# A change to a kernel

A Trainium2 kernel in raw Bass. Each change is traced through the code before it is run; then its result is given, and at the end why.

## The inputs

From the reference program:

~~~python
kernel_name = 'mk_seq_postln_d1_jaxref_r4_fd86f1'
_drawn_inputs = setup_inputs
def setup_inputs(seed: int=0):
    np.random.seed(seed)
    _w = jnp.asarray
    def _L0_attn_setup():
        import math
        import jax, jax.numpy as jnp
        import numpy as np
        N_HEADS = 16
        D_EMBED = 256
        key = jax.random.key(seed)
        ks = jax.random.split(key, 5)
        b, l, d = (2, 512, D_EMBED)
        return {'x': jax.random.normal(ks[0], (b, l, d), dtype=jnp.float32), 'w_in': jax.random.normal(ks[1], (3 * d, d), dtype=jnp.float32) * 0.02, 'b_in': jax.random.normal(ks[2], (3 * d,), dtype=jnp.float32) * 0.02, 'w_out': jax.random.normal(ks[3], (d, d), dtype=jnp.float32) * 0.02, 'b_out': jax.random.normal(ks[4], (d,), dtype=jnp.float32) * 0.02}
    _L0_attn_in = _L0_attn_setup()
    def _L0_ffn_setup():
        import jax, jax.numpy as jnp
        import numpy as np
        N_HEAD = 16
        N_ACTIVE = 4
        D_MODEL = 256
        D_ATTN = 64
        B = 4
        S = 512
        key = jax.random.key(seed)
        ks = jax.random.split(key, 6)
        sc = 1.0 / np.sqrt(D_MODEL).astype(np.float32)
        return {'x': jax.random.normal(ks[0], (B, S, D_MODEL), jnp.float32), 'Wq': jax.random.normal(ks[1], (D_MODEL, N_HEAD * D_ATTN), jnp.float32) * sc, 'bq': jnp.zeros((N_HEAD * D_ATTN,), jnp.float32), 'Wk': jax.random.normal(ks[2], (D_MODEL, N_HEAD * D_ATTN), jnp.float32) * sc, 'bk': jnp.zeros((N_HEAD * D_ATTN,), jnp.float32), 'Wv': jax.random.normal(ks[3], (D_MODEL, N_HEAD * D_ATTN), jnp.float32) * sc, 'bv': jnp.zeros((N_HEAD * D_ATTN,), jnp.float32), 'Wr': jax.random.normal(ks[4], (D_MODEL, N_HEAD), jnp.float32) * sc, 'br': jnp.zeros((N_HEAD,), jnp.float32), 'Wo': jax.random.normal(ks[5], (N_ACTIVE * D_ATTN, D_MODEL), jnp.float32) * (1.0 / np.sqrt(N_ACTIVE * D_ATTN).astype(np.float32)), 'bo': jnp.zeros((D_MODEL,), jnp.float32)}
    _L0_ffn_in = _L0_ffn_setup()
    _d = {'L0_attn_x': _L0_attn_in['x'], 'L0_attn_w_in': _L0_attn_in['w_in'], 'L0_attn_b_in': _L0_attn_in['b_in'], 'L0_attn_w_out': _L0_attn_in['w_out'], 'L0_attn_b_out': _L0_attn_in['b_out'], 'L0_ffn_Wq': _L0_ffn_in['Wq'], 'L0_ffn_bq': _L0_ffn_in['bq'], 'L0_ffn_Wk': _L0_ffn_in['Wk'], 'L0_ffn_bk': _L0_ffn_in['bk'], 'L0_ffn_Wv': _L0_ffn_in['Wv'], 'L0_ffn_bv': _L0_ffn_in['bv'], 'L0_ffn_Wr': _L0_ffn_in['Wr'], 'L0_ffn_br': _L0_ffn_in['br'], 'L0_ffn_Wo': _L0_ffn_in['Wo'], 'L0_ffn_bo': _L0_ffn_in['bo']}
    _x0 = _d['L0_attn_x']
    _d['L0_attn_x'] = jax.random.normal(jax.random.fold_in(jax.random.key(seed), 1), (4, 2048, 256), dtype=_x0.dtype)
    del _x0
    return _d
def setup_inputs(seed=0):
    import zlib
    import numpy as np
    out = dict(_drawn_inputs(seed))
    spreads = {'L0_ffn_bq': (0.0, 0.8),
     'L0_ffn_bk': (0.0, 0.8),
     'L0_ffn_bv': (0.0, 0.1),
     'L0_ffn_br': (0.0, 0.1),
     'L0_ffn_bo': (0.0, 0.1)}
    factors = {'L0_attn_b_in': 5.613}
    for name, (base, spread) in spreads.items():
        noise = np.random.default_rng([zlib.crc32(name.encode()), seed]).standard_normal(out[name].shape)
        drawn = base * np.exp(spread * noise) if base else spread * noise
        out[name] = jnp.asarray(drawn.astype(out[name].dtype))
    for name, factor in factors.items():
        out[name] = (out[name] * factor).astype(out[name].dtype)
    return out
~~~

## The kernel

This version passes the check below. Parts that the changes do not touch are left out, as marked.

~~~python
import concourse.bass as bass
from concourse import mybir
from contextlib import ExitStack
F32 = mybir.dt.float32
BF16 = mybir.dt.bfloat16
U32 = mybir.dt.uint32
I32 = mybir.dt.int32
ALU = mybir.AluOpType
ACT = mybir.ActivationFunctionType
AX = mybir.AxisListType
ds = bass.ds
P = 128
B, L, D = 4, 2048, 256
NT = L // P
KC = D // P
CH = 512
NCH = L // CH
TPC = CH // P
AH, AD = 16, D // 16
GH = P // AD
FH, FD = 4, 64
NR = 16
LV = 3
Q_LEVEL = (0, 0, 0, 1, 1, 2)
K_LEVEL = (0, 1, 2, 0, 1, 0)
SK = len(Q_LEVEL) * AD
TILE = 1024
HALF = L // TILE
EPS = 1e-5
SLOTS = 3
A_SLOTS = 4
UNITS = 4
CREDIT = A_SLOTS
def schedule(mode):
    pe, act, dve = [], [], []
    units = range(2 * UNITS)
    if mode == "A":
        pe = [("A", u, i) for u in units for i in range(8)]
        return pe, pe, pe
    if mode == "AF":
        for u in units:
            A = lambda *i: [("A", u, n) for n in i]
            proj = u % UNITS == 0
            F, T = [("F", u, 0), ("F", u, 1)], [("T", u, 0), ("T", u, 1)]
            P0, P1 = [("P", u, 0)] * proj, [("P", u, 1)] * proj
            pe += A(0) + P0 + F + A(1, 2) + P1 + T + A(3, 4, 5) + [("PV", u, 0)] + A(6, 7) + [("PV", u, 1)]
            act += A(0) + F + A(1, 2) + T + A(3, 4) + [("W", u, 0)] + A(5, 6, 7)
            dve += A(0) + P0 + F + A(1, 2) + P1 + A(3, 4, 5, 6, 7) + [("O", u, 0)]
        return pe, act, dve
    F = lambda u, n: [("F", u, n)] * (u < 2 * UNITS)
    W = lambda u: [("W", u, 0)] * (u < 2 * UNITS)
    P = lambda u, n: [("P", u, n)] * (u % UNITS == 0)
    pe += F(0, 0) + F(0, 1)
    act += F(0, 0) + F(0, 1) + W(0)
    dve += F(0, 0) + F(0, 1)
    for u in units:
        pe += F(u + 1, 0) + [("T", u, 0)] + P(u, 0) + F(u + 1, 1) + [("T", u, 1)] + P(u, 1) \
            + [("PV", u, 0), ("PV", u, 1)]
        act += [("T", u, 0)] + F(u + 1, 0) + [("T", u, 1)] + F(u + 1, 1) + W(u + 1)
        dve += F(u + 1, 0) + P(u, 0) + F(u + 1, 1) + P(u, 1) + [("O", u, 0)]
    return pe, act, dve
def slot_of(mode, tile, n):
    if mode == "F":
        return {"F": tile[2], "T": 2}[tile[0]]
    return n % (A_SLOTS if mode == "A" else SLOTS)
def build(nc, x, w_in, b_in, w_out, b_out, wq, bq, wk, bk, wv, bv, wr, br, wo, bo, out):
    ctx = ExitStack()
    with ctx:
        sb = lambda name, shape, dt=F32: ctx.enter_context(nc.sbuf_tensor(name, shape, dt))
        sem = lambda name: ctx.enter_context(nc.semaphore(name))
        ctx.enter_context(nc.allow_non_contiguous_dma(reason="bias columns"))
        x1_dram = nc.dram_tensor("x1_rows", [NT, P, D], F32).ap()
        ident = sb("ident", [P, P])
        w_inT = sb("w_inT", [P, KC, 3 * D])
        w_outT = sb("w_outT", [P, KC, D])
        wo_sb = sb("wo_sb", [P, KC, D])
        wr_sb = sb("wr_sb", [P, KC, NR])
        b_in_rows = sb("b_in_rows", [P, 3 * D])
        b_out_rows = sb("b_out_rows", [P, D])
        bo_rows = sb("bo_rows", [P, D])
        br_row = sb("br_row", [1, NR])
        qk_bias = sb("qk_bias", [P, 4])
        wv_sel = sb("wv_sel", [P, KC, FH * FD])
        bv_sel = sb("bv_sel", [P, FH * FD])
        wqk_sel = sb("wqk_sel", [P, KC, 2, 2 * FD])
        bqk_sel = sb("bqk_sel", [P, 2])
        one = sb("one", [1, 1])
        split = sb("split", [P, 2, 2, LV, L], BF16)
        stack = sb("stack", [P, 2, 2, L], BF16)
# ... lines 90 to 92 left out
        fk = fk_mem[:, :].bitcast(BF16).rearrange("p (a s l) -> p a s l", a=2, s=2)
        rows_q = fq_mem[:, 0:NT * D].rearrange("p (t d) -> p t d", t=NT)
        rows_k = fk_mem[:, :].rearrange("p (t d) -> p t d", t=NT)
        stats32 = fq_mem[:, NT * D:NT * D + 6 * NT * AH].rearrange("p (s n) -> p s n", s=6)
        vals = sb("vals", [P, NT, FH, FD + 1])
        x1T = sb("x1T", [P, KC, L])
        fo = sb("fo", [P, NT, FH * FD])
        shared = sb("shared", [P, 2 * L])
        probs = shared[:, 0:L]
        probsT = shared[:, L:2 * L].rearrange("p (f k) -> p f k", f=HALF)
        y = shared[:, :].rearrange("p (t d) -> p t d", t=NT)
        qk32 = shared[:, 0:L].rearrange("p (s n) -> p s n", s=4)
        rest32 = shared[:, L:2 * L].rearrange("p (s n) -> p s n", s=4)
# ... lines 106 to 113 left out
        frest = buf_b[:, :].rearrange("p (s n) -> p s n", s=2)
        fmid = buf_c[:, 0:CH // 2].bitcast(BF16)
        nmax = sb("nmax", [P, HALF, NT, AH])
        esum = sb("esum", [P, HALF, NT, AH])
        att = sb("att", [P, NT, AH])
        fmin = sb("fmin", [P, 2, HALF])
        fnmax = sb("fnmax", [P, 2])
        fweight = sb("fweight", [P, 2, HALF])
        fsum = sb("fsum", [P, FD + 1])
        frec = sb("frec", [P, 1])
        mv = sb("mv", [P, NT, 2])
        st = sb("st", [P, TPC, 6])
        mv_chunk = sb("mv_chunk", [P, TPC, 2])
        var = sb("var", [P, NT])
        rstd = sb("rstd", [P, NT])
        newt = sb("newt", [P, NT])
        xsum = sb("xsum", [P, KC])
        xsums = sb("xsums", [P, KC, NCH])
# ... lines 132 to 134 left out
        ps = ctx.enter_context(nc.psum_tensor("ps", [P, 8, CH], F32))
        O_BANK, FP_BANK = 6, 7
        bank = lambda n: ps[:, n, :]
        bank_rows = lambda n: ps[:, n, :].rearrange("p (t d) -> p t d", d=D)
        const_in = sem("const_in")
        const_made = sem("const_made")
# ... lines 141 to 151 left out
        stack_in = [sem("stack_in_even"), sem("stack_in_odd")]
        filled = sem("filled")
        min_ready = sem("min_ready")
        low_ready = sem("low_ready")
        w_ready = sem("w_ready")
        tile_read = sem("tile_read")
        pv_done = sem("pv_done")
        o_read = sem("o_read")
        comb = sem("comb")
# ... lines 161 to 180 left out
        wv_in = sem("wv_in")
        fv_ready = sem("fv_ready")
        fv_read = sem("fv_read")
        fpw_in = sem("fpw_in")
        fp_ready = sem("fp_ready")
        fp_read = sem("fp_read")
        split_act = sem("split_act")
        split_dve = sem("split_dve")
        fsp = sem("fsp")
        N_BODY = 2 * UNITS
        BODIES = FH * 2
        Q_STEPS = K_STEPS = 4
        LN_STEPS, BN_STEPS = 6, 3
        COMB_STEPS = 6
        ROUTE_STEPS = 11
        N_CONST = 8
        HEAD_DMAS = 12
        SEL_DMAS = 8
        SPLIT_ACT, SPLIT_DVE = 4, 2
        PROJ = (FH + 1) * NCH
        class Phase:
            def __init__(self, mode):
                self.mode = mode
                self.pe, self.act, self.dve = schedule(mode)
                self.fills = [t for t in self.pe if t[0] in "AFT"]
                self.reads = [t for t in self.act if t[0] in "AFT"]
                self.tiles = len(self.fills)
                self.mins = [t for t in self.dve if t[0] in "AF"]
                self.slot = {t: slot_of(mode, t, n) for n, t in enumerate(self.fills)}
                self.fill_no = {t: n + 1 for n, t in enumerate(self.fills)}
                self.read_no = {t: n + 1 for n, t in enumerate(self.reads)}
                self.min_no = {t: n + 1 for n, t in enumerate(self.mins)}
            def before(self, tile):
                n = self.fill_no[tile] - 1
                for j in range(n - 1, -1, -1):
                    if self.slot[self.fills[j]] == self.slot[tile]:
                        return self.read_no[self.fills[j]]
                return max(self.read_no[t] for t in self.fills if self.slot[t] == self.slot[tile]) - self.tiles
        PA, PAF, PF = Phase("A"), Phase("AF"), Phase("F")
        def filled_before(b):
            return 0 if b is None else BODIES * (PA.tiles + PAF.tiles * b)
        def mins_before(b):
            return 0 if b is None else BODIES * (len(PA.mins) + len(PAF.mins) * b)
        H = P // 2
        q32, k32, q_rest, k_rest = f32s[:, 0, :], f32s[:, 1, :], frest[:, 0, :], frest[:, 1, :]
        def q_to(i, c, par=0):
            return fq[:, par, i, ds(c * CH, CH)]
        def k_to(i, c, par=0):
            return fk[:, par, i, ds(c * CH, CH)]
        def flat(ap):
            return ap.rearrange("p a n -> p (a n)")
        def ring(slot):
            return flat(ps[:, 2 * slot:2 * slot + 2, :])
        def next_batches(eng, step):
            with eng.Fori(0, B - 1) as b:
                step(b, PAF)
            step(B - 1, PF)
        block = ctx.enter_context(nc.Block())
        @block.sync
        def _(sp):
            row = lambda v: v.rearrange("(a n) -> a n", a=1)
            sp.dma_start(w_rows, w_in.rearrange("(t p) d -> p t d", p=P)).then_inc(const_in, 16)
            sp.dma_start(w_out_rows, w_out.rearrange("(t p) d -> p t d", p=P)).then_inc(const_in, 16)
# ... lines 244 to 251 left out
            def load_rows(dst, src, done, free):
                with sp.Fori(0, NCH) as c:
                    for what, count in free:
                        sp.wait_ge(what, count)
                    sp.dma_start(dst[:, ds(c * TPC, TPC), :], src(c).rearrange("t p d -> p t d")).then_inc(done, 16)
            x_chunk = lambda b: lambda c: x_rows[ds((b * NCH + c) * TPC, TPC), :, :]
            def stack_heads(b, before, tiles, load_head=None):
                with sp.Fori(0, 2) as hh:
                    sp.wait_ge(q_split, (b + 1) * NCH * Q_STEPS)
                    sp.wait_ge(k_split, (b + 1) * NCH * K_STEPS)
                    for r in range(GH):
                        sp.wait_ge(filled, before + (hh * (GH - 1) * tiles if r == 0 else (hh * GH + r - 1) * tiles))
                        for side, levels in ((0, Q_LEVEL), (1, K_LEVEL)):
                            for g, lv in enumerate(levels):
                                sp.dma_start(stack[g * AD:(g + 1) * AD, r % 2, side, :],
                                             flat(split[r * AD:(r + 1) * AD, side, ds(hh, 1), lv, :])
                                             ).then_inc(stack_in[r % 2], 16)
                        if load_head and r % UNITS == 0:
                            load_head(hh * 2 + r // UNITS + 1)
            load_rows(rows_k, x_chunk(0), x_in, ())
            load_rows(rows_q, x_chunk(0), mid_in, ())
            stack_heads(0, 0, PA.tiles // 2)
            def step(b, phase):
                if phase is PAF:
                    load_rows(rows_k, x_chunk(b + 1), x_in,
                              ((y_ready, b * 2 * NCH), (x_tr, (b * 2 + 1) * NCH)))
                with sp.Fori(0, NCH) as c:
                    sp.wait_ge(n_ready, (b * 2 * NCH + c + 1) * TPC)
                    sp.dma_start(x1_dram[ds(c * TPC, TPC), :, :].rearrange("t p d -> p t d"),
                                 y[:, ds(c * TPC, TPC), :]).then_inc(n_out, 16)
                with sp.Fori(0, FH) as h:
                    sp.wait_ge(rt, (b + 1) * ROUTE_STEPS)
                    i = sp.value_load(head_i[0:1, ds(h % FH, 1)], min_val=0, max_val=NR - 1)
                    sp.dma_start(wv_sel[:, :, ds(h * FD, FD)],
                                 wv[:, ds(i * FD, FD)].rearrange("(c p) n -> p c n", p=P)).then_inc(wv_in, 16)
                    sp.dma_start(bv_sel[:, ds(h * FD, FD)],
                                 bv[ds(i * FD, FD)].partition_broadcast(P)).then_inc(wv_in, 16)
                def load_head(hh):
                    done = (b * PROJ + hh * NCH) * 2
                    i = sp.value_load(head_i[0:1, ds(hh % FH, 1)], min_val=0, max_val=NR - 1)
                    sp.wait_ge(fp_ready, done)
                    sp.wait_ge(fp_read, done)
                    for s, (w, bias) in enumerate(((wq, bq), (wk, bk))):
                        for twice in range(2):
                            sp.dma_start(wqk_sel[:, :, s, twice * FD:(twice + 1) * FD],
                                         w[:, ds(i * FD, FD)].rearrange("(c p) n -> p c n", p=P)).then_inc(fpw_in, 16)
                            sp.dma_start(bqk_sel[twice * FD:(twice + 1) * FD, s:s + 1],
                                         bias[ds(i * FD, FD)].rearrange("(p a) -> p a", a=1)).then_inc(fpw_in, 16)
# ... lines 300 to 315 left out
        def _(pool):
            pool.memset(ident[:, :], 0.0).then_inc(const_made, 1)
            pool.memset(one[:, :], 1.0).then_inc(const_made, 1)
            pool.memset(vals[:, :, :, FD:FD + 1], 1.0).then_inc(const_made, 1)
# ... lines 320 to 322 left out
            def split_keys(b):
                with pool.Fori(0, NCH) as c:
                    k = b * NCH + c
                    level = lambda lv: split[:, 1, :, lv, ds(c * CH, CH)]
                    keys, rest = qk32[:, 2:4, :], rest32[:, 2:4, :]
                    pool.wait_ge(k_split, k * K_STEPS + 1)
                    pool.tensor_tensor(rest, keys, level(0), ALU.subtract).then_inc(k_split, 1)
                    pool.wait_ge(k_split, k * K_STEPS + 3)
                    pool.tensor_tensor(level(2), rest, level(1), ALU.subtract).then_inc(k_split, 1)
            split_keys(0)
            def step(b, phase):
# ... lines 334 to 340 left out
                def split_head(hh, par):
                    with pool.Fori(0, NCH) as c:
                        k = b * PROJ + hh * NCH + c
                        H = P // 2
# ... lines 345 to 348 left out
                        qr, kr = (lambda r: frest[r[0]:r[1], 0, :]), (lambda r: frest[r[0]:r[1], 1, :])
                        pool.wait_ge(fp_read, k * 2 + 2)
                        pool.wait_ge(filled, filled_before(b) + (hh - 1) * 2 * phase.tiles)
                        pool.tensor_copy(q_to(0, every), q32(every))
                        pool.drain()
# ... lines 354 to 372 left out
                        pool.drain()
                with pool.Fori(0, FH) as h:
                    split_head(h + 1, (h + 1) % 2)
                with pool.Fori(0, NCH) as c:
# ... lines 377 to 382 left out
        def _(pe):
            pe.wait_ge(const_made, 4)
            pe.wait_ge(const_in, 16 * N_CONST)
            for cc in range(KC):
                for t in range(6):
                    col = cc * 2 * CH + t * P
                    pe.transpose(ps[:, col // CH, col % CH:col % CH + P],
                                 w_rows[:, t, cc * P:(cc + 1) * P], ident[:, :])
                for t in range(KC):
                    last = pe.transpose(ps[:, 4 + cc, t * P:(t + 1) * P],
                                        w_out_rows[:, t, cc * P:(cc + 1) * P], ident[:, :])
            last.then_inc(wT_ready, 1)
            pe.wait_ge(wT_read, 1)
            for s in range(4):
                last = pe.matmul(ps[:, 6, s:s + 1], buf_c[0:1, s * P:(s + 1) * P], one[:, :],
                                 start=True, stop=True)
            last.then_inc(wT_ready, 1)
            pe.wait_ge(wT_read, 2)
            def project_rows(done, rowsT, w, bank0):
                for t in range(TPC):
                    for cc in range(KC):
                        last = pe.matmul(ps[:, bank0 + t // 2, (t % 2) * D:(t % 2 + 1) * D],
                                         rowsT[:, cc, t * P:(t + 1) * P], w[:, cc, :],
                                         start=(cc == 0), stop=(cc == KC - 1))
                last.then_inc(done, 1)
            def transpose_chunk(done, rows, c, bank0):
                for cc in range(KC):
                    for t in range(TPC):
                        last = pe.transpose(ps[:, bank0 + cc, t * P:(t + 1) * P],
                                            rows[:, c * TPC + t, cc * P:(cc + 1) * P], ident[:, :])
                last.then_inc(done, 1)
            def queries_keys(b, free, router=None):
                def transpose_x(c):
                    pe.wait_ge(xT_ready, b * 2 * NCH + c)
                    transpose_chunk(x_tr, rows_k, c, 0)
# ... lines 418 to 422 left out
                if router:
                    router()
                for c in range(NCH):
                    k = b * NCH + c
                    pe.wait_ge(xT_ready, b * 2 * NCH + c + 1)
                    pe.wait_ge(q32_ready, k)
                    pe.wait_ge(k32_ready, k * 2)
                    for s in range(4):
                        for cc in range(KC):
                            last = pe.matmul(bank(2 + s), w_inT[:, cc, s * P:(s + 1) * P], xT[c % 2][:, cc, :],
                                             start=(cc == 0), stop=(cc == KC - 1))
                        last.then_inc(qk_ready, 1)
                    if c + 2 < NCH:
                        transpose_x(c + 2)
            def scores(phase, b, h, qp):
                it = h * 2 + qp
                ab = 0 if b is None else b + 1
                start = filled_before(b) + CREDIT + it * phase.tiles
                if phase is not PF:
                    pe.wait_ge(q32_ready, (ab + 1) * NCH)
                    pe.wait_ge(k32_ready, (ab + 1) * NCH * 2)
                if phase is not PA:
                    pe.wait_ge(fv_read, (b + 1) * NCH)
                    pe.wait_ge(fsp, b * PROJ + (h + 1) * NCH)
                for tile in phase.pe:
                    kind, u, n = tile
                    par, jj = u // UNITS, u % UNITS
                    if kind == "PV":
                        pe.wait_ge(tile_read, start + phase.read_no["T", u, n])
                        if n == 0:
                            pe.wait_ge(o_read, b * FH * NT + it * N_BODY + u)
                        for kt in range(NT // 2):
                            last = pe.matmul(
                                ps[:, O_BANK, n * (FD + 1):(n + 1) * (FD + 1)], probsT[:, n, kt * P:(kt + 1) * P],
                                flat(vals[:, n * (NT // 2) + kt, ds(h, 1), :]),
                                start=(kt == 0), stop=(kt == NT // 2 - 1))
                        last.then_inc(pv_done, 1)
                        continue
                    if kind == "P":
                        project_chunk(b, h + 1, qp * 2 + par, n)
                        continue
                    slot = phase.slot[tile]
                    pe.wait_ge(tile_read, start + phase.before(tile))
                    if kind == "T":
                        pe.wait_ge(tile_read, start + phase.read_no["F", u, n])
                    if kind == "A" and n == jj == 0:
                        pe.wait_ge(stack_in[par], (ab * BODIES + it + 1) * HEAD_DMAS * 16)
                    for j in range(2):
                        dst = 2 * slot + j
                        if kind == "A":
                            t, col = TPC * jj + n // HALF, (n % HALF) * TILE + j * CH
                            last = pe.matmul(bank(dst), stack[0:SK, par, 0, t * P:(t + 1) * P],
                                             stack[0:SK, par, 1, col:col + CH], start=True, stop=True)
                        elif kind == "F":
                            col = n * TILE + j * CH
                            for s in range(3):
                                last = pe.matmul(bank(dst), flat(fq[:, ds(h % 2, 1), s, ds(qp * TILE + u * P, P)]),
                                                 flat(fk[:, ds(h % 2, 1), s // 2, col:col + CH]),
                                                 start=(s == 0), stop=(s == 2))
                        else:
                            col = n * TILE + j * CH
                            for kt in range(TPC):
                                last = pe.transpose(ps[:, dst, kt * P:(kt + 1) * P],
                                                    probs[:, col + kt * P:col + (kt + 1) * P], ident[:, :])
                    last.then_inc(filled, 1)
            def project_chunk(b, hh, c, s):
                k = b * PROJ + hh * NCH + c
                pe.wait_ge(fpw_in, (b * (FH + 1) + hh + 1) * SEL_DMAS * 16)
                pe.wait_ge(fp_read, k * 2 + s)
                for cc in range(KC):
                    last = pe.matmul(bank(FP_BANK), wqk_sel[:, cc, s, :], x1T[:, cc, ds(c * CH, CH)],
                                     start=(cc == 0), stop=(cc == KC - 1))
                last.then_inc(fp_ready, 1)
            queries_keys(0, ())
            with pe.Fori(0, FH) as h:
                with pe.Fori(0, 2) as qp:
                    scores(PA, None, h, qp)
            def step(b, phase):
                def transpose_x(c):
                    pe.wait_ge(xT_ready, (b * 2 + 1) * NCH + c)
                    transpose_chunk(x_tr, rows_q, c, 0)
                def output(c):
                    pe.wait_ge(o1T_ready, b * 2 * NCH + c + 1)
                    pe.wait_ge(y_ready, b * 2 * NCH + c)
                    project_rows(yp_ready, oT, w_outT, 6)
                pe.wait_ge(mid_in, (b + 1) * NCH * 16)
                pe.wait_ge(tile_read, filled_before(b) + CREDIT)
                transpose_x(0)
                transpose_x(1)
                for c in range(NCH):
                    pe.wait_ge(xT_ready, (b * 2 + 1) * NCH + c + 1)
                    pe.wait_ge(v_read, b * NCH + c)
                    project_rows(v_ready, xT[c % 2], w_inT[:, :, 2 * D:3 * D], 2)
# ... lines 516 to 521 left out
                    transpose_chunk(o1_tr, fo, c, 4)
                output(NCH - 1)
                for c in range(NCH):
                    pe.wait_ge(n_ready, (b * 2 * NCH + c + 1) * TPC)
                    if c >= 2:
                        pe.wait_ge(x1T_ready, b * NCH + c - 1)
                    transpose_chunk(x1_tr, y, c, 2 * (c % 2))
                def router():
                    pe.wait_ge(rt, b * ROUTE_STEPS + 1)
                    for cc in range(KC):
                        last = pe.matmul(ps[0:1, 6, 0:NR], xsum[:, cc:cc + 1], wr_sb[:, cc, :],
                                         start=(cc == 0), stop=(cc == KC - 1))
                    last.then_inc(rt_mm, 1)
                if phase is PAF:
                    queries_keys(b + 1, ((x1T_ready, (b + 1) * NCH),), router)
                else:
                    router()
                pe.wait_ge(wv_in, (b + 1) * 2 * FH * 16)
                if phase is PAF:
                    pe.wait_ge(q32_ready, (b + 2) * NCH)
                    pe.wait_ge(k32_ready, (b + 2) * NCH * 2)
                for c in range(NCH):
                    if c >= 2:
                        pe.wait_ge(fv_read, b * NCH + c - 1)
                    project_chunk(b, 0, c, 0)
                    project_rows(fv_ready, x1T[:, :, c * CH:(c + 1) * CH], wv_sel, 2 + 2 * (c % 2))
                    project_chunk(b, 0, c, 1)
                with pe.Fori(0, FH) as h:
                    with pe.Fori(0, 2) as qp:
                        scores(phase, b, h, qp)
                k = (b * 2 + 1) * NCH
                def transpose_fo(c):
                    if c >= 2:
                        pe.wait_ge(o1T_ready, k + c - 1)
                    transpose_chunk(o1_tr, fo, c, 2 * (c % 2))
                pe.wait_ge(tile_read, filled_before(b) + CREDIT + BODIES * phase.tiles)
                pe.wait_ge(o_read, (b + 1) * FH * NT)
                transpose_fo(0)
                transpose_fo(1)
                for c in range(NCH):
                    pe.wait_ge(o1T_ready, k + c + 1)
                    pe.wait_ge(fp_read, (b + 1) * PROJ * 2)
                    if c >= 2:
                        pe.wait_ge(y_ready, k + c - 1)
                    project_rows(yp_ready, xT[c % 2], wo_sb, 4 + 2 * (c % 2))
                    if c + 2 < NCH:
                        transpose_fo(c + 2)
            next_batches(pe, step)
        @block.scalar
        def _(act):
            act.wait_ge(const_made, 4)
            act.activation(frec[0:1, :], one[:, :], ACT.Copy).then_inc(tile_read, CREDIT)
            def chunk_copy(done, dst, src_bank):
                act.activation(dst, ps[:, src_bank:src_bank + 2, :], ACT.Copy).then_inc(done, 1)
            def keys(b, free, router=None):
                def copy_x(c):
                    act.wait_ge(x_tr, b * 2 * NCH + c + 1)
                    if c >= 2:
                        act.wait_ge(qk_ready, (b * NCH + c - 1) * 4)
                    chunk_copy(xT_ready, xT[c % 2], 0)
# ... lines 582 to 588 left out
                for c in range(NCH):
                    k = b * NCH + c
                    level = lambda lv: split[:, 1, :, lv, c * CH:(c + 1) * CH]
                    act.wait_ge(k_split, k * K_STEPS)
                    for s in (2, 3):
                        act.wait_ge(qk_ready, k * 4 + s + 1)
                        act.activation(qk32[:, s, :], bank(2 + s), ACT.Identity,
                                       bias=qk_bias[:, s:s + 1]).then_inc(k32_ready, 1)
                    act.wait_ge(k32_ready, k * 2 + 2)
                    act.activation(level(0), qk32[:, 2:4, :], ACT.Copy).then_inc(k_split, 1)
                    if c + 2 < NCH:
                        copy_x(c + 2)
                    act.wait_ge(k_split, k * K_STEPS + 2)
                    act.activation(level(1), rest32[:, 2:4, :], ACT.Copy).then_inc(k_split, 1)
            def exps(phase, b, h, qp):
                it = h * 2 + qp
                start = filled_before(b) + it * phase.tiles
                mins = mins_before(b) + it * len(phase.mins)
                for tile in phase.act:
                    kind, u, n = tile
                    par, jj = u // UNITS, u % UNITS
                    if kind == "W":
                        act.wait_ge(low_ready, b * FH * NT + it * N_BODY + u + 1)
                        act.activation(fweight[:, u % 2, :], fmin[:, u % 2, :], ACT.Exp,
                                       bias=fnmax[:, u % 2:u % 2 + 1], scale=-1.0).then_inc(w_ready, 1)
                        continue
                    src = ring(phase.slot[tile])
                    if kind == "A":
                        act.wait_ge(min_ready, mins + phase.min_no[tile])
                        where = (slice(None), n % HALF, TPC * jj + n // HALF, ds(it * 2 + par, 1))
                        act.activation(src, src, ACT.Exp, bias=nmax[where], scale=-1.0,
                                       accum_out=esum[where]).then_inc(tile_read, 1)
                    elif kind == "F":
                        act.wait_ge(min_ready, mins + phase.min_no[tile])
                        act.activation(probs[:, n * TILE:(n + 1) * TILE], src, ACT.Exp,
                                       bias=fmin[:, u % 2, n:n + 1], scale=-1.0).then_inc(tile_read, 1)
                    else:
                        act.wait_ge(filled, start + phase.fill_no[tile])
                        act.wait_ge(pv_done, (b * FH * NT + it * N_BODY + u) * 2)
                        act.activation(probsT[:, n, :], src, ACT.Copy).then_inc(tile_read, 1)
            keys(0, ())
            with act.Fori(0, FH) as h:
                with act.Fori(0, 2) as qp:
                    exps(PA, None, h, qp)
            def join_halves(b):
                act.wait_ge(comb, b * COMB_STEPS + 2)
                act.activation(stats32[:, 1:3, :], stats32[:, 1:3, :], ACT.Exp).then_inc(comb_e, 1)
            join_halves(0)
            def copy_x(b, c):
                act.wait_ge(x_tr, (b * 2 + 1) * NCH + c + 1)
                if c < 2:
                    act.wait_ge(yp_ready, b * 2 * NCH)
                else:
                    act.wait_ge(v_ready, b * NCH + c - 1)
                chunk_copy(xT_ready, xT[c % 2], 0)
            copy_x(0, 0)
            copy_x(0, 1)
            def step(b, phase):
                def roots(n):
                    act.wait_ge(ln, n * LN_STEPS + 1)
                    act.activation(rstd[:, :], var[:, :], ACT.Sqrt).then_inc(ln_sq, 1)
# ... lines 650 to 656 left out
                for c in range(NCH):
                    act.wait_ge(x1_tr, b * NCH + c + 1)
                    for cc in range(KC):
                        last = act.activation(x1T[:, cc, c * CH:(c + 1) * CH], bank(2 * (c % 2) + cc), ACT.Copy,
                                              accum_out=xsums[:, cc, c:c + 1])
                    last.then_inc(x1T_ready, 1)
                def router():
                    act.wait_ge(rt, b * ROUTE_STEPS + 3)
                    act.activation(route[:, NR:2 * NR], route[:, 0:NR], ACT.Exp, bias=route[:, 48:49],
                                   accum_out=route[:, 49:50]).then_inc(rt_e, 1)
                if phase is PAF:
                    keys(b + 1, ((n_out, (b * 2 + 1) * NCH * 16), (filled, filled_before(b))), router)
                else:
                    router()
                with act.Fori(0, NCH) as c:
                    k = b * PROJ + c
                    act.wait_ge(fp_read, k * 2 + 1)
                    act.activation(q_to(0, c), q32, ACT.Copy).then_inc(split_act, 1)
                    act.activation(q_to(2, c)[0:H], q32[0:H], ACT.Copy)
                    act.wait_ge(fsp, k)
                    act.wait_ge(fp_ready, k * 2 + 2)
                    act.activation(k32, bank(FP_BANK), ACT.Identity, bias=bqk_sel[:, 1:2]).then_inc(fp_read, 1)
                    act.wait_ge(fp_read, k * 2 + 2)
                    act.activation(k_to(0, c), k32, ACT.Copy).then_inc(split_act, 1)
                    act.wait_ge(split_dve, (b * NCH + c) * SPLIT_DVE + 1)
                    act.activation(q_to(1, c), q_rest, ACT.Copy).then_inc(split_act, 1)
                    act.wait_ge(split_dve, (b * NCH + c) * SPLIT_DVE + 2)
                    act.activation(fmid, k_rest, ACT.Copy).then_inc(split_act, 1)
                with act.Fori(0, FH) as h:
                    act.wait_ge(n_out, (b * 2 + 1) * NCH * 16)
                    if phase is PAF:
# ... lines 688 to 691 left out
                if phase is PAF:
                    join_halves(b + 1)
                act.wait_ge(fsp, (b + 1) * PROJ)
                for c in range(NCH):
                    k = (b * 2 + 1) * NCH + c
# ... lines 697 to 706 left out
        def _(dve):
# ... lines 708 to 722 left out
            dve.wait_ge(wT_ready, 2)
            dve.tensor_copy(qk_bias[:, :], ps[:, 6, 0:4]).then_inc(wT_read, 1)
            dve.wait_ge(wT_read, 3)
            def queries(b, free, used):
                with dve.Fori(0, NCH) as c:
# ... lines 728 to 730 left out
                    for what, count in free:
                        dve.wait_ge(what, count)
                    dve.wait_ge(filled, used)
                    dve.wait_ge(qk_ready, k * 4 + 2)
                    dve.wait_ge(q_split, k * Q_STEPS)
# ... lines 736 to 746 left out
                    dve.tensor_tensor(level(2), rest, level(1), ALU.subtract).then_inc(q_split, 1)
            def read_chunk(b, hh, c, s):
                k = b * PROJ + hh * NCH + c
                if s == 0:
                    dve.wait_ge(fsp, k)
                dve.wait_ge(fp_ready, k * 2 + s + 1)
                dve.tensor_scalar(f32s[:, s, :], bank(FP_BANK), bqk_sel[:, s:s + 1],
                                  -float(FD) ** -0.5 if s == 0 else 1.0, ALU.add, ALU.mult).then_inc(fp_read, 1)
            def minima(phase, b, h, qp):
                it = h * 2 + qp
                start = filled_before(b) + it * phase.tiles
                units = 0 if b is None else b * FH * NT + it * N_BODY
                for tile in phase.dve:
                    kind, u, n = tile
                    par, jj = u // UNITS, u % UNITS
                    if kind in "AF":
                        dve.wait_ge(filled, start + phase.fill_no[tile])
                        src = ring(phase.slot[tile])
                    if kind == "A":
# ... lines 766 to 775 left out
                    else:
                        dve.wait_ge(w_ready, units + u + 1)
                        dve.wait_ge(pv_done, (units + u + 1) * 2)
                        for half in range(HALF):
                            part = ps[:, O_BANK, half * (FD + 1):(half + 1) * (FD + 1)]
# ... lines 781 to 794 left out
            def join_halves(b):
# ... lines 796 to 798 left out
                base = b * COMB_STEPS
                dve.wait_ge(tile_read, filled_before(b) + CREDIT)
                dve.tensor_tensor(stats32[:, 0, :], lows[:, 0, :], lows[:, 1, :], ALU.min).then_inc(comb, 1)
                dve.wait_ge(comb, base + 1)
# ... lines 803 to 815 left out
            def step(b, phase):
# ... lines 817 to 848 left out
                def norm_chunk(c):
                    for t in range(TPC):
                        at = c * TPC + t
                        rows = flat(y[:, ds(at, 1), :])
                        last = dve.tensor_scalar(rows, rows, mv[:, ds(at, 1), 0],
                                                 rstd[:, ds(at, 1)], ALU.subtract, ALU.mult)
                    last.then_inc(n_ready, TPC)
# ... lines 856 to 900 left out
                dve.memset(order[:, FH:8], -float(NR))
                dve.tensor_scalar(order[:, 0:FH], order[:, 0:FH], -1.0, None, ALU.mult).then_inc(rt, 1)
                dve.drain()
                dve.max(back, order).then_inc(rt, 1)
# ... lines 905 to 908 left out
                with dve.Fori(0, NCH // 2) as pair:
                    for half in range(2):
# ... lines 911 to 918 left out
                        dve.tensor_tensor(q_rest, q32, q_to(0, c), ALU.subtract).then_inc(split_dve, 1)
                        dve.wait_ge(wv_in, (b + 1) * 2 * FH * 16)
                        dve.wait_ge(fv_ready, b * NCH + c + 1)
                        for t in range(TPC):
# ... lines 923 to 948 left out
_INS = ["x", "w_in", "b_in", "w_out", "b_out"]
_ALL = ["L0_attn_" + n for n in _INS] + ["L0_ffn_" + n for n in
                                         ("Wq", "bq", "Wk", "bk", "Wv", "bv", "Wr", "br", "Wo", "bo")]
def kernel(**inputs):
# ... lines 953 to 958 left out
    for name in _ALL:
        a = _np.ascontiguousarray(inputs[name])
        arrays[f"in_{name}"] = a
        args.append(nc.dram_tensor(f"in_{name}", a.shape, _mybir.dt.from_np(a.dtype), kind="ExternalInput").ap())
    out = nc.dram_tensor("out_rows", (B, L, D), _mybir.dt.float32, kind="ExternalOutput").ap()
# ... lines 964 to 967 left out
~~~

## The check

Each version is built for the chip and then run in the instruction-level simulator with its race detector on. The run must end, and the outputs must be finite and agree with the reference within bounds. A version can fail by a data race, a semaphore race, a deadlock, NaN or inf, wrong values, a read of memory that it has not written, or a refusal by the build. The simulator fills memory that was never written with NaN and refuses most reads of bytes that still belong to an earlier tile. The race detector takes semaphore waits and drains, with what follows from them, as order. Queue order serves between TensorE's matmuls and transposes, except in the row-tile case below; on another engine it does not order a compute instruction's write after an earlier compute instruction's read, whatever the distance. It also counts as data races, when nothing orders them, two engines on one PSUM bank and 32-partition quadrant, reads included; two matmuls from different row tiles of one tiling mode into one bank and quadrant; and two Pool instructions in which different Q7 cores both read or both write the same 16 partitions, the cores being counted from each operand's start partition. A wait on an engine's compute instruction covers its earlier compute instructions. Most reads of SBUF or PSUM bytes last written under another tensor's name are refused, padding included.

## Change 1, to the kernel above

~~~diff
--- before.py
+++ after.py
@@ -41,11 +41,13 @@
         for u in units:
             A = lambda *i: [("A", u, n) for n in i]
             proj = u % UNITS == 0
-            F, T = [("F", u, 0), ("F", u, 1)], [("T", u, 0), ("T", u, 1)]
+            Q = lambda i: [("Q", u, i)]
+            F = [("F", u, 0), ("F", u, 1)]
             P0, P1 = [("P", u, 0)] * proj, [("P", u, 1)] * proj
-            pe += A(0) + P0 + F + A(1, 2) + P1 + T + A(3, 4, 5) + [("PV", u, 0)] + A(6, 7) + [("PV", u, 1)]
-            act += A(0) + F + A(1, 2) + T + A(3, 4) + [("W", u, 0)] + A(5, 6, 7)
-            dve += A(0) + P0 + F + A(1, 2) + P1 + A(3, 4, 5, 6, 7) + [("O", u, 0)]
+            pe += P0 + A(0) + F + P1 + A(1) + Q(0) + A(2, 3) + Q(1) + A(4) + Q(2) + [("PV", u, 0)] + A(5) \
+                + Q(3) + A(6, 7) + [("PV", u, 1)]
+            act += A(0) + F + Q(0) + A(1) + Q(1) + A(2, 3) + Q(2) + A(4) + Q(3) + A(5) + [("W", u, 0)] + A(6, 7)
+            dve += A(0) + P0 + F + P1 + A(1, 2, 3, 4, 5, 6, 7) + [("O", u, 0)]
         return pe, act, dve
     F = lambda u, n: [("F", u, n)] * (u < 2 * UNITS)
     W = lambda u: [("W", u, 0)] * (u < 2 * UNITS)
@@ -59,10 +61,17 @@
         act += [("T", u, 0)] + F(u + 1, 0) + [("T", u, 1)] + F(u + 1, 1) + W(u + 1)
         dve += F(u + 1, 0) + P(u, 0) + F(u + 1, 1) + P(u, 1) + [("O", u, 0)]
     return pe, act, dve
-def slot_of(mode, tile, n):
-    if mode == "F":
-        return {"F": tile[2], "T": 2}[tile[0]]
-    return n % (A_SLOTS if mode == "A" else SLOTS)
+def slots_of(mode, fills):
+    slots, n = {}, 0
+    for tile in fills:
+        if tile[0] == "Q":
+            slots[tile] = "own"
+        elif mode == "F":
+            slots[tile] = {"F": tile[2], "T": 2}[tile[0]]
+        else:
+            slots[tile] = n % (A_SLOTS if mode == "A" else SLOTS)
+            n += 1
+    return slots
 def build(nc, x, w_in, b_in, w_out, b_out, wq, bq, wk, bk, wv, bv, wr, br, wo, bo, out):
     ctx = ExitStack()
     with ctx:
@@ -202,11 +211,11 @@
             def __init__(self, mode):
                 self.mode = mode
                 self.pe, self.act, self.dve = schedule(mode)
-                self.fills = [t for t in self.pe if t[0] in "AFT"]
-                self.reads = [t for t in self.act if t[0] in "AFT"]
+                self.fills = [t for t in self.pe if t[0] in "AFTQ"]
+                self.reads = [t for t in self.act if t[0] in "AFTQ"]
                 self.tiles = len(self.fills)
                 self.mins = [t for t in self.dve if t[0] in "AF"]
-                self.slot = {t: slot_of(mode, t, n) for n, t in enumerate(self.fills)}
+                self.slot = slots_of(mode, self.fills)
                 self.fill_no = {t: n + 1 for n, t in enumerate(self.fills)}
                 self.read_no = {t: n + 1 for n, t in enumerate(self.reads)}
                 self.min_no = {t: n + 1 for n, t in enumerate(self.mins)}
@@ -444,11 +453,17 @@
                 if phase is not PA:
                     pe.wait_ge(fv_read, (b + 1) * NCH)
                     pe.wait_ge(fsp, b * PROJ + (h + 1) * NCH)
+                waited = [-phase.tiles]
+                def wait_read(n):
+                    if n > waited[0]:
+                        waited[0] = n
+                        pe.wait_ge(tile_read, start + n)
                 for tile in phase.pe:
                     kind, u, n = tile
                     par, jj = u // UNITS, u % UNITS
                     if kind == "PV":
-                        pe.wait_ge(tile_read, start + phase.read_no["T", u, n])
+                        last_part = ("Q", u, 2 * n + 1) if phase is PAF else ("T", u, n)
+                        wait_read(phase.read_no[last_part])
                         if n == 0:
                             pe.wait_ge(o_read, b * FH * NT + it * N_BODY + u)
                         for kt in range(NT // 2):
@@ -459,12 +474,25 @@
                         last.then_inc(pv_done, 1)
                         continue
                     if kind == "P":
+                        if n == 0 and phase is PAF:
+                            wait_read(phase.before(("Q", u, 0)))
                         project_chunk(b, h + 1, qp * 2 + par, n)
                         continue
+                    if kind == "Q":
+                        if n % 2 == 0:
+                            wait_read(phase.read_no["F", u, n // 2])
+                        wait_read(phase.before(tile))
+                        if u % UNITS == n == 0:
+                            pass
+                        for kt in range(TPC):
+                            col = n * CH + kt * P
+                            last = pe.transpose(ps[:, FP_BANK, kt * P:(kt + 1) * P], probs[:, col:col + P], ident[:, :])
+                        last.then_inc(filled, 1)
+                        continue
                     slot = phase.slot[tile]
-                    pe.wait_ge(tile_read, start + phase.before(tile))
+                    wait_read(phase.before(tile))
                     if kind == "T":
-                        pe.wait_ge(tile_read, start + phase.read_no["F", u, n])
+                        wait_read(phase.read_no["F", u, n])
                     if kind == "A" and n == jj == 0:
                         pe.wait_ge(stack_in[par], (ab * BODIES + it + 1) * HEAD_DMAS * 16)
                     for j in range(2):
@@ -611,6 +639,12 @@
                         act.wait_ge(low_ready, b * FH * NT + it * N_BODY + u + 1)
                         act.activation(fweight[:, u % 2, :], fmin[:, u % 2, :], ACT.Exp,
                                        bias=fnmax[:, u % 2:u % 2 + 1], scale=-1.0).then_inc(w_ready, 1)
+                        continue
+                    if kind == "Q":
+                        act.wait_ge(filled, start + phase.fill_no[tile])
+                        act.wait_ge(pv_done, (b * FH * NT + it * N_BODY + u) * 2)
+                        act.activation(probsT[:, n // 2, (n % 2) * CH:(n % 2 + 1) * CH], bank(FP_BANK),
+                                       ACT.Copy).then_inc(tile_read, 1)
                         continue
                     src = ring(phase.slot[tile])
                     if kind == "A":
~~~

### Trace

1. The diff, hunk by hunk.
 - `schedule("AF")`: the two `T` tiles become four `Q` tiles. P0 moves ahead of A(0), P1 ahead of A(1), and the act and dve orders change.
 - `slots_of`: `Q` gets slot "own"; other AF tiles still rotate over 3 slots (banks 0-5).
 - `Phase`: `fills` and `reads` admit `Q`, so `filled` and `tile_read` totals change.
 - `scores`: `wait_read` elides weaker waits on `tile_read`; PV waits on Q(2n+1); P0 gains a wait on the previous Q read; a `Q` branch transposes 512 columns of `probs` into `FP_BANK` (bank 7).
 - `exps`: a `Q` branch copies bank 7 into a quarter of `probsT`.

2. Counts. An AF unit fills 8 A + 2 F + 4 Q = 14 tiles, so a body has 8*14 = 112 (it was 96). ACT reads the same 14. `filled_before` multiplies by `PAF.tiles`, so printed bases for `filled` and `tile_read` follow. The `stack_heads` call inside `step` is left out, so its argument is unseen. Half of 112 is 56, exactly units 0-3, so an even split would still fit. `PA` keeps 64 tiles with n % 4.

3. Does `wait_read` drop a wait that is needed? `tile_read` only grows, and `waited[0]` starts at -112 for PAF. A lower count than one already waited for adds nothing. For PA, the first tile has before = 61 - 64 = -3, which exceeds -64, so it is emitted as start - 3. Each trip of the hardware loops runs the same emitted sequence with its own `start`. The elision is sound.

4. Does the AF order deadlock? Unit 0 on PE: P0, A0, F0, F1, P1, A1, Q0, A2, A3, Q1, A4, Q2, PV0, A5, Q3, A6, A7, PV1. ACT reads are A0=1, F0=2, F1=3, Q0=4, A1=5, Q1=6, A2=7, A3=8, Q2=9, A4=10, Q3=11, A5=12, then W, A6=13, A7=14.
 Slots are A0:0, F0:1, F1:2, A1:0, A2:1, A3:2, A4:0, A5:1, A6:2, A7:0.
 The PE needs: A1 needs read 1; Q0 needs 2; A2 needs 2; A3 needs 3; Q1 needs 4; A4 needs 5; Q2 needs 6; PV0 needs 6; A5 needs 7; Q3 needs 9; A6 needs 8; A7 needs 10; PV1 needs 11.
 Each such read depends only on tiles PE issued earlier: read 9 is Q2 and follows A3, both before Q3. W waits for `low_ready`, which belongs to the F minima. PV0 of unit u waits for O of unit u-1, whose inputs are PV1(u-1) and W(u-1). No cycle appears in the printed lines.

5. Middle trip, unit 1, slot turnover: ten rotating tiles per unit, so A0 has n=10 and slot 1, previous user A5 (read 12). F0 has slot 2 (A6, read 13), and F1 slot 0 (A7, read 14). Body wrap: 80 rotating tiles, and `before` takes the maximum read of the slot minus 112. That covers the previous body's last users.

6. `probs` and `probsT`. Is `probs` overwritten while Q transposes it? ACT's F(u+1,0) waits for `min_ready` of that tile, hence for PE to fill F(u+1,0), queued after Q(u,3). TensorE matmuls complete in program order, per the Trainium skill's TensorE page, so the Q reads have ended. `probsT` is rewritten only after `pv_done` reaches (…+u)*2. Quarter n goes to half n//2, columns (n%2)*512, matching col = n*512. PV half 0 waits for Q1, half 1 for Q3. These accesses hold.

7. Legality of Q: four fp32 128x128 transposes fill 512 columns, one 2 KiB bank. ACT reads PSUM and writes SBUF. Both operands are legal.

8. Bank 7 in the direction Q to P. At unit 4, P0 waits for `before(("Q", 4, 0))`, which is Q(3,3)'s read. ACT has therefore finished with bank 7 before `project_chunk` writes it. At unit 0 the value is Q(7,3)'s read number, 7*14+11 = 109, minus 112 = -3, so the previous body's last Q read is covered. This direction closes.

9. Bank 7 in the direction P to Q. `project_chunk(..., 1)` writes `bank(FP_BANK)` and increments `fp_ready`. The reader is DVE: `dve.tensor_scalar(f32s[:, s, :], bank(FP_BANK), ...).then_inc(fp_read, 1)`. The `minima` line that calls it is partly left out, but `read_chunk` is the printed reader and `schedule` puts P1 on the dve list after F.
 What does Q(0) of unit 0 or 4 wait for before writing the same bank? Its lines are `wait_read(phase.read_no["F", u, 0])`, then `wait_read(phase.before(tile))`, then
 `if u % UNITS == n == 0: pass`.
 The branch singles out exactly the Q that follows P1 and emits nothing. No `fp_read` wait appears there.

10. Could another edge order the P1 read before Q(0)?
 - P1 on PE waits `fp_read >= k*2 + 1`, which is P0's read only.
 - A1, between P1 and Q0, waits for A0's read, already implied or earlier.
 - Q0 waits for F0's read. ACT makes that after `min_ready` for F0, which DVE signals before it reaches P1: the dve order is A0, P0, F0, F1, P1, A1.
 - `before(Q(0,0))` is the previous body's Q, older still.
 - `stack_in` is waited for only at n == jj == 0 of an A, before P1.
 The first PE wait that implies DVE passed P1 would be on A1's read (A4's `before`), since ACT needs A1's minimum, and dve does A1 after P1. That comes after Q0 and Q1.
 So PE may transpose into bank 7 while DVE still reads P1's projection there. The reverse is equally open: nothing but `fp_ready` gates DVE.

11. Does PE queue order help? It orders P1's write before Q0's write, yet says nothing about a VectorE read between. The Trainium skill's PSUM page states that a TensorE write and a VectorE read of one bank and quadrant at once is a collision that hardware does not arbitrate. The key-projection values could also be overwritten, with effects on `f32s[:, 1, :]`, but the missing order is met with the first such pair, in unit 0 of the first AF body.

12. Remaining: entry to PF. The step's end waits for `tile_read` at all bodies and for `fp_read` at (b+1)*PROJ*2 before banks 6-7 are used by `project_rows`. So bank 7 is free again there.

13. Weighing: slot counts, elided waits, `probsT` halves and the Q-to-P turnover hold. The P1-to-Q(0) turnover in bank 7 has no ordering on any schedule, so the detector should report it in the first PAF body. Wrong values would be only a later symptom of the same gap. The forecast is a data race between the DVE read of P1 and the PE write of Q(0).

Verdict before the run: it fails with a data race (chance of passing: 4 in 100).

### Result

The version failed with a data race.

~~~text
PsumBankConflict: PSUM bank conflict (core 0): DVE READ(ps) and the earlier PE WRITE(ps) both use PSUM bank 7, partitions 0-31, and nothing orders them: the earlier instruction is PE instruction #1406 and engine DVE is only synchronized with PE instructions through #1400.
Prior Instruction I-3036 :  PE Matmult out=[dt.float32@ps_set+3968:[[4096, 128], [1, 128]]] in=[dt.float32@ident_set:[[128, 128], [1, 128]], dt.float32@shared_set+384:[[4096, 128], [1, 128]]] start_tensor_calc=True stop_tensor_calc=True is_transpose=True tile_size=(128, 128) tile_position=(0, 0)  update:S[filled]++1
Current Instruction I-9366 : DVE TensorScalarPtr wait:S[fp_ready]>=R[DVE_tmp_9363] out=[dt.float32@buf_a_set+512:[[1024, 128], [1, 512]]] in=[dt.float32@ps_set+3584:[[4096, 128], [1, 512]], dt.float32@bqk_sel_set+1:[[2, 128], [1, 1]], 1] op0=AluOpType.add reverse0=False op1=AluOpType.mult reverse1=False apply_transpose=False is_tensor_scalar_addr=False is_scalar_tensor_tensor=False is_tensor_tensor_scan=False negate_second_output=False  update:S[fp_read]++1
~~~

## Trying a fix

Step 9 found this. PE #1406 is the last transpose of `Q(0)`: `ps` 3968, `shared` 384. The DVE read of `ps` 3584 into `buf_a` 512 is P1's, synchronized only through #1400. The `pass` must become a wait for that `fp_read` increment.

~~~diff
--- before.py
+++ after.py
@@ -484,5 +484,5 @@
                         wait_read(phase.before(tile))
                         if u % UNITS == n == 0:
-                            pass
+                            pe.wait_ge(fp_read, (b * PROJ + (h + 1) * NCH + qp * 2 + par) * 2 + 2)
                         for kt in range(TPC):
                             col = n * CH + kt * P
~~~

For P1's chunk k, the count k*2 + 2 includes both its reads, so PE cannot transpose into bank 7 before DVE has read it. DVE reaches P1 after A0, P0, F0 and F1, all issued by PE before Q(0), so no cycle is visible. Later `fp_read` increments need a later projection and follow this wait. The other bank 7 turnovers already have waits. The left-out `minima` and `stack_heads` lines, and a hidden second fault, remain the risk. Chance of passing: 90 in 100.

The patched version passed the check.

The run confirms that the `fp_read` wait closes the reported conflict and that no second fault hid behind it in the simulator; the patched version was not run on a chip. The patch cures the fault: `Q(0)` of units 0 and 4 now follows DVE's P1 read. It gives up the overlap of that read with `Q(0)` and with what TensorE has queued behind it. The same wait before A(1) would also do, but would hold A(1) back as well.

## Why change 1 failed

A PSUM bank goes back to TensorE only after a wait that implies the previous reader's read; this is the check's rule on two engines in one bank and quadrant. Before the change the T tiles used only ring banks 0-5. Inside the AF bodies bank 7 held projections alone, and `project_chunk` waits for `fp_read` before it writes.

A chip could give wrong results if the two accesses met (not run): the Trainium skill's PSUM page says a TensorE write and VectorE read of one bank and quadrant at once raise an error and corrupt the read; Q(0) could also overwrite P1's result.

The trace in hindsight. Steps 9 and 10 decided it, and both hold: the `pass` branch, then the check that the first PE wait implying DVE's P1 read is A4's wait for read 5, after Q0 and Q1. The result settles the doubt in step 9, that the call to `read_chunk` stands in a left-out line of `minima`: DVE is the reader. Step 2 leaves the `stack_heads` argument in `step` unseen; the patched version passed with that line untouched. The placing in "the first PAF body" in step 13 is plausible, but the message names no body.

To carry over. When a change gives a PSUM bank a second use, check each turnover direction separately: each TensorE write needs a wait implying the earlier VectorE or ScalarE read, and the reader's place in its own engine's order decides whether an existing wait does so.
